# A change to a kernel

A Trainium2 kernel in raw Bass. Each change is traced through the code before it is run; then its result is given, and at the end why.

## The inputs

The reference program's inputs, by name, type and shape:

~~~text
L0_attn_h: float32 [4, 1024, 128]
L0_attn_ln_w: float32 [2, 128]
L0_attn_ln_b: float32 [2, 128]
L0_attn_Wk: float32 [2, 128, 128]
L0_attn_Wv: float32 [2, 128, 128]
L0_attn_Wr: float32 [2, 128, 128]
L0_attn_Wo: float32 [2, 128, 128]
L0_ffn_router_w: float32 [128, 8]
L0_ffn_router_b: float32 [8]
L0_ffn_w_c_fc: float32 [8, 128, 512]
L0_ffn_b_c_fc: float32 [8, 1, 512]
L0_ffn_w_gate: float32 [8, 128, 512]
L0_ffn_b_gate: float32 [8, 1, 512]
L0_ffn_w_c_proj: float32 [8, 512, 128]
L0_ffn_b_c_proj: float32 [8, 1, 128]
~~~

## The kernel

This version passes the check below. Parts that the changes do not touch are left out, as marked.

~~~python
from contextlib import ExitStack
import numpy as np
import concourse.bass as bass
from concourse import mybir
ALU = mybir.AluOpType
ACT = mybir.ActivationFunctionType
AX = mybir.AxisListType
F32 = mybir.dt.float32
F32R = mybir.dt.float32r
BF16 = mybir.dt.bfloat16
U32 = mybir.dt.uint32
P = 128
B, T, L = 4, 1024, 2
TILES = T // P
HT = TILES // 2
HALF = HT * P
QUARTERS = 4
QT = TILES // QUARTERS
E, K, H = 8, 2, 512
HC = H // P
CAP = int(1.2 * K * T // E)
COLS = CAP + CAP % 2
PART = 104
PARTS = 3
SLOTS = PART * PARTS
GROUPS = -(-E * SLOTS // (4 * P))
ROWS = GROUPS * 4 * P
POINTS = E * HC
FAR = float(1 << 20)
EPS = 1e-5
DECAY = 0.95
assert CAP <= COLS <= SLOTS and L == 2 and K == 2
RING = 4
OUT_RING = 3
SLOT_RING = 3
TENSOR_HEAD = [("turn", 0, 0), ("kvr", 0, 0), ("turn", 0, 1), ("kvr", 0, 1), ("out", 0, 0), ("out", 0, 1),
# ... lines 37 to 40 left out
SCALAR_HEAD = [("turned", 0, 0), ("high", 0, 0), ("kr", 0, 0), ("turned", 0, 1), ("high", 1, 0), ("kr", 0, 1),
# ... lines 42 to 45 left out
VECTOR_HEAD = [("stats", 0, 0), ("stats", 0, 1), ("norm", 0, 0), ("norm", 0, 1), ("mix", 0, 0), ("mix", 0, 1),
# ... lines 47 to 53 left out
POOL_HEAD = [("rstd", 0, 0), ("rstd", 0, 1), ("low", 0, 0), ("low", 1, 0), ("rstd", 0, 2), ("rstd", 0, 3),
# ... lines 55 to 59 left out
FILL = {("weights", 0, 0): 12, ("turn", 0, 0): 5, ("kvr", 0, 0): 5, ("kvr", 0, 1): 1, ("turn", 0, 2): 11,
        ("kvr", 0, 2): 4, ("kvr", 0, 3): 1, ("turn", 0, 4): 3, ("turn", 0, 5): 6, ("turn", 1, 2): 9, ("kvr", 1, 2): 2,
        ("kvr", 1, 3): 2, ("slots", 0, 0): 10}
TENSOR_MIX = {9: [("turn", 0)], 10: [("kvr", 0)], 12: [("turn", 1)], 13: [("kvr", 1)], 14: [("out", 0)],
              17: [("out", 1)], 18: [("turn", 2)], 20: [("kvr", 2)], 21: [("turn", 3)], 22: [("kvr", 3)],
              24: [("out", 2)], 26: [("out", 3)]}
TENSOR_ROUTE = {2: [("turn", 4)], 3: [("turn", 5)], 4: [("logits", 0)], 5: [("logits", 1)], 8: [("count", 0)]}
SCALAR_MIX = {9: [("turned", 0)], 10: [("kr", 0)], 12: [("turned", 1)], 13: [("kr", 1)], 19: [("turned", 2)],
              20: [("kr", 2)], 21: [("turned", 3)], 23: [("kr", 3)]}
SCALAR_ROUTE = {2: [("turned", 4)], 4: [("turned", 5)], 6: [("lead", 0)]}
VECTOR_MIX = {6: [("norm", 0)], 9: [("norm", 1)], 11: [("mix", 0)], 14: [("mix", 1)], 15: [("add", 0), ("stats", 2)],
# ... lines 71 to 73 left out
VECTOR_AHEAD = {27: [("stats", 0)], 31: [("stats", 1)]}
VECTOR_ROUTE = {0: [("norm", 4)], 1: [("norm", 5)], 4: [("top", 0)], 5: [("top", 1), ("choice", 0)], 8: [("rows", 0)]}
VECTOR_COMBINE = {10: [("gather_sum", 1, 0)], 13: [("final_norm", 1, 0)], 29: [("gather_sum", 1, 1)],
                  31: [("final_norm", 1, 1)], 3: [("gather_sum", 2, 2)], 6: [("final_norm", 2, 2)],
                  7: [("gather_sum", 2, 3)], 9: [("final_norm", 2, 3)]}
VECTOR_COMBINE_LAST = {3: [("gather_sum", 2, 2)], 6: [("final_norm", 2, 2)], 7: [("gather_sum", 2, 3)],
# ... lines 80 to 82 left out
POOL_MIX = {15: [("rstd", 2)], 17: [("rstd", 3)], 26: [("rstd", 4)], 31: [("rstd", 5)]}
POOL_AHEAD = {28: [("rstd", 0)], 31: [("rstd", 1)]}
POOL_ROUTE = {6: [("shares", 0)]}
SCATTER_FROM = 9
GATHERS = {**{p: (2, 12 + p) for p in range(0, 4)}, **{p: (1, p - 4) for p in range(4, 9)},
           **{p: (1, p - 20) for p in range(25, 32)}}
GATHERS_LAST = {**{p: (2, 12 + p) for p in range(0, 4)}, **{p: (1, p - 4) for p in range(4, 20)}}
POOL_COMBINE = {10: [(1, 0)], 29: [(1, 1)], 3: [(2, 2)], 7: [(2, 3)]}
POOL_COMBINE_LAST = {3: [(2, 2)], 7: [(2, 3)], 10: [(1, 0)], 14: [(1, 1)], 18: [(1, 2)], 22: [(1, 3)]}
OUT_STORES = {0: [(2, 1), (2, 2)], 1: [(2, 3)], 2: [(1, 0)]}
OUT_STORES_LAST = {0: [(2, 1), (2, 2)], 1: [(2, 3)], 2: [(1, 0)], 3: [(1, 1)], 4: [(1, 2)], 5: [(1, 3)]}
PROJECTIONS = ({1: (0,), 2: (1,), 3: (2,)}, {2: (0,), 3: (1, 2)})
SLOT_TURNS = {6: (0, 3), 18: (0, 4), 28: (1, 0), 29: (1, 1), 30: (1, 2)}
VECTOR_TAIL = [("gather_sum", 0), ("gather_sum", 1), ("gather_sum", 2), ("final_norm", 0), ("gather_sum", 3),
               ("final_norm", 1), ("final_norm", 2), ("final_norm", 3)]
def nth(b, per, k):
    return b * per + k
def step(b, n):
    return nth(b, 4, n + 1) if n < 4 else nth(b, 2, n - 3)
def mixed_by(b):
    return 4 * (max(b, 1) + 1)
def banks_between(b):
    return 2 if b < 2 else 1
def stored(b, i):
    return len([c for c in range(E * (b + 1)) if c % OUT_RING == i])
def later(b):
    return b > 0
def time_mix_moe(nc, h, ln_w, ln_b, Wk, Wv, Wr, Wo, router_w, router_b, w_fc, b_fc, w_gate, b_gate,
                 w_proj, b_proj, out):
    with ExitStack() as ctx:
        def sb(name, shape, dt=F32):
            return ctx.enter_context(nc.sbuf_tensor(name, shape, dt))
        def sem(name):
            return ctx.enter_context(nc.semaphore(name))
        ident = sb("ident", [P, P])
        upto = sb("upto", [P, P], BF16)
        ones = sb("ones", [P, P], BF16)
        decay = sb("decay", [P, HALF])
        power = sb("power", [P, HT])
        expert_id = sb("expert_id", [P, TILES * K * E])
        expert_base = sb("expert_base", [P, TILES * K * E])
        lnw_sb = sb("lnw_sb", [P, L])
        lnb_sb = sb("lnb_sb", [P, L])
        w_mix = sb("w_mix", [P, 4 * L, P])
        router_sb = sb("router_sb", [P, E])
        rbias_sb = sb("rbias_sb", [P, E])
        fc_hi = sb("fc_hi", [P, E, H], F32R)
        fc_lo = sb("fc_lo", [P, E, H], F32R)
        gate_hi = sb("gate_hi", [P, E, H], F32R)
        gate_lo = sb("gate_lo", [P, E, H], F32R)
        proj_sb = sb("proj_sb", [P, E, HC, P])
        bfc_sb = sb("bfc_sb", [P, E, HC])
        bgate_sb = sb("bgate_sb", [P, E, HC])
        bproj_sb = sb("bproj_sb", [P, E, P])
# ... lines 137 to 141 left out
        shifted = sb("shifted", [P, 2, 3, TILES])
        rstd = sb("rstd", [P, 2, 3, TILES])
# ... lines 144 to 146 left out
        x_ln = sb("x_ln", [P, RING, TILES, P])
# ... lines 148 to 153 left out
        share = sb("share", [P, RING, TILES, K])
# ... lines 155 to 166 left out
        hidden = sb("hidden", [P, 2, HC, SLOTS])
        o_sb = sb("o_sb", [PART, OUT_RING, PARTS, P])
        picked = sb("picked", [P, TILES, K, P])
        w_raw = picked[:, 0:L * 2, :, :].rearrange("p (w l) k d -> p (w l k) d", l=L)
        w_in = prod[:, :, :, :].rearrange("p r c s -> p r (c s)")[:, :, 0:2 * H]
        y_stats = sb("y_stats", [P, TILES, 6])
        y_moments = sb("y_moments", [P, TILES, 2])
        y_shifted = sb("y_shifted", [P, TILES])
        y_rstd = sb("y_rstd", [P, TILES])
        pair = [[ctx.enter_context(nc.psum_tensor(f"pair{i}{n}", [P, 512], F32)) for n in "gh"] for i in range(2)]
        ps_o = ctx.enter_context(nc.psum_tensor("ps_o", [P, 512], F32))
        bank = [ctx.enter_context(nc.psum_tensor(f"bank{i}", [P, 512], F32)) for i in range(3)]
        def mix_banks(b, n):
            if banks_between(b) == 2 and n % 2:
                return pair[0][0], pair[0][1], pair[1][0]
            return bank
        def out_bank(b, n):
            if b >= 2:
                return bank[1 + n % 2]
            return pair[1][1] if b == 0 and n % 2 else ps_o
        def route_banks(b):
            return (pair[1][1],) * 3 if b == 0 else bank
        def route_turned(b):
            return picked[:, HT:TILES, :, :].rearrange("p j k d -> p (j k d)") if b == 0 else normT
        slot_rows = nc.dram_tensor("slot_rows", [ROWS, P], F32, kind="Internal").ap()
        expert_rows = [nc.dram_tensor(f"expert_rows{i}", [E * SLOTS, P], F32, kind="Internal").ap()
# ... lines 193 to 243 left out
        slots_copied = sem("slots_copied")
        weights_high = sem("weights_high")
        weights_split = sem("weights_split")
        g_made = sem("g_made")
        h_made = sem("h_made")
        g_copied = sem("g_copied")
        prod_made = sem("prod_made")
        hidden_made = sem("hidden_made")
        o_made = sem("o_made")
        o_copied = sem("o_copied")
        o_stored = [sem(f"o_stored{i}") for i in range(OUT_RING)]
        gathered = [sem(f"gathered{q}") for q in range(QUARTERS)]
        part_made = sem("part_made")
        y_made = sem("y_made")
        y_stats_made = sem("y_stats_made")
        y_moments_made = sem("y_moments_made")
        y_shifted_made = sem("y_shifted_made")
        y_rstd_made = sem("y_rstd_made")
        y_normed = sem("y_normed")
        out_stored = [sem(f"out_stored{q}") for q in range(QUARTERS)]
        h_view = h.rearrange("b (j p) d -> b p j d", p=P)
        out_view = out.rearrange("b (j p) d -> b p j d", p=P)
        slot_view = slot_rows.rearrange("(g j p) d -> g p j d", p=P, j=4)
        expert_view = [rows.rearrange("(e i p) d -> e p i d", i=PARTS, p=PART) for rows in expert_rows]
        block = ctx.enter_context(nc.Block())
        @block.sync
        def _(sp):
            def load_x(b):
                if b >= 2:
                    sp.wait_ge(normed_made[1], nth(b - 2, 2, 2))
                sp.dma_start(x_in[:, b % 2, :, :], h_view[b]).then_inc(x_loaded[b % 2], 16)
            def load_expert(e):
                if e >= 2:
                    sp.wait_ge(weights_split, e - 1)
                sp.dma_start(w_in[:, e % 2, 0:H], w_gate[e]).then_inc(expert_weights_in[e % 2], 16)
                sp.dma_start(w_in[:, e % 2, H:2 * H], w_fc[e]).then_inc(expert_weights_in[e % 2], 16)
            def load_slots(b, groups):
                for g in groups:
                    if g == 0:
                        sp.wait_ge(scattered, nth(b, 16 * TILES * K, 16 * TILES * K))
                        if later(b):
                            sp.wait_ge(slots_turned, nth(b - 1, GROUPS, GROUPS))
                        else:
                            sp.wait_ge(rows_zeroed, 16 * GROUPS)
                    elif g >= SLOT_RING:
                        sp.wait_ge(slots_turned, nth(b, GROUPS, g - SLOT_RING + 1))
                    sp.dma_start(slot_x[:, g % SLOT_RING, :, :], slot_view[g]).then_inc(slots_loaded[g], 16)
            def store_expert(b, e):
                if e == 0 and b >= 2:
                    for q in range(QUARTERS):
                        sp.wait_ge(gathered[q], nth(b - 2, 16 * K * QT, 16 * K * QT))
                sp.wait_ge(o_copied, nth(b, E, e + 1))
                i = (b * E + e) % OUT_RING
                sp.dma_start(expert_view[b % 2][e], o_sb[:, i, :, :]).then_inc(o_stored[i], 16)
            def store_out(b, q):
                sp.wait_ge(y_normed, nth(b, QUARTERS, q + 1))
                sp.dma_start(out_view[b][:, QT * q:QT * q + QT, :],
                             picked[:, QT * q:QT * q + QT, 0, :]).then_inc(out_stored[q], 16)
            def period(b):
                for e in range(E):
                    if e == 5 and b + 1 < B:
                        load_slots(b + 1, range(SLOT_RING))
                    store_expert(b, e)
                    if e == 1 and b + 3 < B:
                        load_x(b + 3)
                    for behind, q in (OUT_STORES if b + 1 < B else OUT_STORES_LAST).get(e, ()):
                        if b >= behind:
                            store_out(b - behind, q)
                    if e == 5 and b + 1 < B:
                        load_slots(b + 1, range(SLOT_RING, GROUPS))
            load_x(0)
            for i, w in ((2, Wr), (3, Wo)):
                sp.dma_start(w_raw[:, L * i:L * i + L, :], w.rearrange("l e d -> e l d")).then_inc(mix_weights_in, 16)
            load_expert(0)
            load_expert(1)
            load_x(1)
            sp.dma_start(router_sb[:, :], router_w).then_inc(router_in, 16)
            sp.dma_start(rbias_sb[:, :], router_b.partition_broadcast(P)).then_inc(router_in, 16)
            sp.wait_ge(zeroed, 1)
            for g in range(GROUPS):
                sp.dma_start(slot_view[g], slot_x[:, 0, :, :]).then_inc(rows_zeroed, 16)
            load_expert(2)
            load_expert(3)
            with nc.allow_non_contiguous_dma("per-feature columns"):
                sp.dma_start(bfc_sb[:, :, :], b_fc.rearrange("e a (c p) -> p e (a c)", p=P)).then_inc(small_in, 16)
                sp.dma_start(bgate_sb[:, :, :], b_gate.rearrange("e a (c p) -> p e (a c)", p=P)).then_inc(small_in, 16)
            for e in range(4, E):
                load_expert(e)
            sp.dma_start(bproj_sb[:, :, :], b_proj.rearrange("e a d -> (e a d)").partition_broadcast(P))\
              .then_inc(bproj_in, 16)
            for e in range(E):
                sp.dma_start(proj_sb[:, e, :, :], w_proj[e].rearrange("(c p) d -> p c d", p=P)).then_inc(proj_in, 16)
            load_x(2)
            load_slots(0, range(GROUPS))
            for b in range(B):
                period(b)
            for q in range(QUARTERS):
                store_out(B - 1, q)
            for q in range(QUARTERS):
                sp.wait_ge(out_stored[q], nth(B, 16, 0))
        @block.tensor
        def _(pe):
            def fill(stage, b, n, ps):
                for _ in range(FILL.get((stage, b, n), 0)):
                    nc.tensor.matmul(ps[:, :].rearrange("p (j d) -> p j d", d=P), ones[:, :],
                                     ones[:, :].rearrange("p (o d) -> p o d", o=1).to_broadcast([P, 4, P]),
                                     start=True, stop=True)
            def turn(b, n):
                last = n // 4
                between = banks_between(b)
                if not last and step(b, n) > between:
# ... lines 355 to 371 left out
                for j in range(HT):
                    mm = nc.tensor.transpose(ps[:, P * j:P * j + P], source[:, HT * (n % 2) + j, :], ident[:, :])
                mm.then_inc(turned_ps[last], 1)
            def kvr(b, n):
                half = slice(HALF * (n % 2), HALF * (n % 2) + HALF)
# ... lines 377 to 403 left out
            def out(b, n):
# ... lines 405 to 414 left out
                for j in range(HT):
                    mm = nc.tensor.matmul(out_bank(b, n)[:, P * j:P * j + P],
                                          mixed[:, HALF * (n % 2) + P * j:HALF * (n % 2) + P * j + P],
                                          w_mix[:, 3 * L + n // 2, :], start=True, stop=True)
                mm.then_inc(out_made, 1)
            def logits(b, half):
                pe.wait_ge(router_in, 16 * 2)
# ... lines 422 to 429 left out
                for j in range(HT):
                    t = HT * half + j
                    mm = nc.tensor.matmul(route_banks(b)[2][:, E * t:E * t + E], route_turned(b)[:, P * t:P * t + P],
                                          router_sb[:, :], start=True, stop=True)
                mm.then_inc(logits_made, 1)
            def count(b, _):
                if later(b):
# ... lines 437 to 451 left out
                for j in range(TILES):
                    mm = nc.tensor.matmul(counts[:, :, 1, :], ones[:, :],
                                          chosen[:, j:j + 1, 0, :].to_broadcast([P, TILES, E]),
                                          start=False, stop=(j == TILES - 1), skip_group_check=True)
                mm.then_inc(counts_made, 1)
            stages = {"turn": turn, "kvr": kvr, "out": out, "logits": logits, "count": count}
            def turn_slots(b, g):
                mixed = min(step(b + 1, 3), 4 * B)
                if g == 0:
                    pe.wait_ge(r_copied, mixed)
                    pe.wait_ge(turned_sb[1], step(b, 5))
                if g == 1:
                    pe.wait_ge(k_copied, mixed)
                    pe.wait_ge(x_added, mixed - 1)
                    pe.wait_ge(rows_made, b + 1)
                if g == 2:
                    pe.wait_ge(kv_made, mixed)
                    pe.wait_ge(x_added, mixed)
                    pe.wait_ge(logits_copied, nth(b, 2, 2))
                if g < 2 and later(b):
                    pe.wait_ge(slots_copied, nth(b - 1, GROUPS, 4 + g))
                if g >= 3:
                    pe.wait_ge(slots_copied, nth(b, GROUPS, g - 2))
                if g == 3 and b + 1 < B:
                    pe.wait_ge(turned_sb[1], step(b + 1, 5))
                if g == 4 and b + 1 < B:
                    pe.wait_ge(rows_made, b + 2)
                if g == 4 and b + 2 < B:
                    pe.wait_ge(x_added, step(b + 2, 0))
                fill("slots", b, g, bank[g % 3])
                pe.wait_ge(slots_loaded[g], nth(b, 16, 16))
                for j in range(4):
                    mm = nc.tensor.transpose(bank[g % 3][:, P * j:P * j + P], slot_x[:, g % SLOT_RING, j, :],
                                             ident[:, :])
                mm.then_inc(slots_turned, 1)
            def hidden_pair(b, e, j):
                c = e * HC + j
                cols = slice(e * SLOTS, e * SLOTS + COLS)
                chunk = slice(P * j, P * j + P)
                if j == 0:
                    pe.wait_ge(slots_copied, nth(b, GROUPS, (e * SLOTS + COLS - 1) // (4 * P) + 1))
                    if not later(b):
                        pe.wait_ge(weights_split, e + 1)
# ... lines 495 to 500 left out
                for which, (hi, lo, made) in enumerate(((gate_hi, gate_lo, g_made), (fc_hi, fc_lo, h_made))):
                    ps = pair[c % 2][which][:, 0:COLS]
                    nc.tensor.matmul(ps, hi[:, e, chunk], slotT_hi[:, cols], start=True, stop=False)
                    nc.tensor.matmul(ps, hi[:, e, chunk], slotT_lo[:, cols], start=False, stop=False)
                    nc.tensor.matmul(ps, lo[:, e, chunk], slotT_hi[:, cols], start=False, stop=True).then_inc(made, 1)
            def project(b, e, part):
                if part == 0:
                    pe.wait_ge(hidden_made, nth(b, 2 * E, 2 * e + 2))
                    if e or later(b):
                        pe.wait_ge(o_copied, nth(b, E, e))
                if not later(b) and e == 0 and part == 0:
                    pe.wait_ge(proj_in, 16 * E)
                    pe.wait_ge(x_added, step(1, 3))
                for c in range(HC):
                    mm = nc.tensor.matmul(ps_o[0:PART, P * part:P * part + P],
                                          hidden[:, e % 2, c, PART * part:PART * part + PART], proj_sb[:, e, c, :],
                                          start=(c == 0), stop=(c == HC - 1))
                if part == PARTS - 1:
                    mm.then_inc(o_made, 1)
            def period(b):
                for point in range(POINTS):
                    e, j = divmod(point, HC)
                    hidden_pair(b, e, j)
                    if b + 1 < B:
                        for name, n in TENSOR_ROUTE.get(point, ()):
                            stages[name](b + 1, n)
                    if e > 0:
                        for part in PROJECTIONS[b + 2 < B].get(j, ()):
                            project(b, e - 1, part)
                    if point == 1 and b > 0:
                        for part in range(PARTS):
                            project(b - 1, E - 1, part)
                    if point in SLOT_TURNS:
                        ahead, g = SLOT_TURNS[point]
                        if b + ahead < B:
                            turn_slots(b + ahead, g)
                    if b + 2 < B:
                        for name, n in TENSOR_MIX.get(point, ()):
                            stages[name](b + 2, n)
            pe.wait_ge(consts_made, 6)
            fill("weights", 0, 0, ps_o)
            pe.wait_ge(mix_weights_in, 16 * 4)
            for i in range(4 * L):
                mm = nc.tensor.transpose(pair[0][i // 4][:, P * (i % 4):P * (i % 4) + P], w_raw[:, i, :], ident[:, :])
            mm.then_inc(weights_turned, 1)
            for name, b, n in TENSOR_HEAD:
                stages[name](b, n)
            for g in range(3):
                turn_slots(0, g)
            for b in range(B):
                period(b)
            for part in range(PARTS):
                project(B - 1, E - 1, part)
        @block.scalar
        def _(act):
            def turned(b, n):
                half = n % 2
                last = n // 4
                act.wait_ge(turned_ps[last], step(b, n))
                if last and later(b):
                    act.wait_ge(r_made, mixed_by(b) - 1 + half)
                elif not last and step(b, n) > 2:
                    act.wait_ge(r_made, step(b, n) - 2)
                if n < 2 and b >= 2:
                    act.wait_ge(logits_made, nth(b - 1, 2, half + 1))
                if last and not later(b):
                    act.wait_ge(weights_turned, 1)
                tokens = slice(HALF * half, HALF * half + HALF)
                if not last:
                    nc.scalar.activation(normT[:, tokens], mix_banks(b, n)[0][:, :], ACT.Identity,
                                         bias=lnb_sb[:, n // 2:n // 2 + 1],
                                         scale=lnw_sb[:, n // 2:n // 2 + 1]).then_inc(turned_sb[0], 1)
                else:
                    nc.scalar.activation(route_turned(b)[:, tokens], route_banks(b)[0][:, :], ACT.Copy)\
                      .then_inc(turned_sb[1], 1)
# ... lines 576 to 590 left out
            def lead(b, _):
                act.wait_ge(gap_made, nth(b, 1, 1))
                if later(b):
                    act.wait_ge(share_made, nth(b - 1, 1, 1))
                nc.scalar.activation(gap_t[:, :], gap[:, :], ACT.Tanh, scale=0.5).then_inc(gap_turned, 1)
            stages = {"turned": turned, "kr": kr, "lead": lead}
            def copy_slots(b, g):
                act.wait_ge(slots_turned, nth(b, GROUPS, g + 1))
                if later(b):
                    act.wait_ge(h_made, nth(b - 1, POINTS, HC * min(E, (4 * P * (g + 1) - 1) // SLOTS + 1)))
                nc.scalar.activation(slotT_hi[:, 4 * P * g:4 * P * g + 4 * P], bank[g % 3][:, :], ACT.Copy)\
                  .then_inc(slots_high, 1)
            def high(e, _):
                act.wait_ge(expert_weights_in[e % 2], 32 * (e // 2 + 1))
                nc.scalar.activation(gate_hi[:, e, :], w_in[:, e % 2, 0:H], ACT.Copy)
                nc.scalar.activation(fc_hi[:, e, :], w_in[:, e % 2, H:2 * H], ACT.Copy).then_inc(weights_high, 1)
            def gate_copy(b, e, j):
                c = e * HC + j
                act.wait_ge(g_made, nth(b, POINTS, c + 1))
                if c == 0 and not later(b):
                    act.wait_ge(small_in, 16 * 2)
                if c >= 2 or later(b):
                    act.wait_ge(prod_made, nth(b, POINTS, c - 1))
                nc.scalar.activation(gate_s[:, c % 2, :], pair[c % 2][0][:, 0:COLS], ACT.Identity,
                                     bias=bgate_sb[:, e, j:j + 1]).then_inc(g_copied, 1)
            def silu(b, e, i):
                act.wait_ge(prod_made, nth(b, POINTS, e * HC + 2 * i + 2))
                if e >= 2 or later(b):
                    act.wait_ge(o_made, nth(b, E, e - 1))
                nc.scalar.activation(hidden[:, e % 2, 2 * i:2 * i + 2, 0:COLS], prod[:, e % 2, 2 * i:2 * i + 2, :],
                                     ACT.Silu).then_inc(hidden_made, 1)
            stages["high"] = high
            def period(b):
                for point in range(POINTS):
                    e, j = divmod(point, HC)
                    gate_copy(b, e, j)
                    if j == 0 and e > 0:
                        silu(b, e - 1, 1)
                    if point == 0 and b > 0:
                        silu(b - 1, E - 1, 1)
                    if j == 2:
                        silu(b, e, 0)
                    if b + 1 < B:
                        for name, n in SCALAR_ROUTE.get(point, ()):
                            stages[name](b + 1, n)
                    if point in SLOT_TURNS:
                        ahead, g = SLOT_TURNS[point]
                        if b + ahead < B:
                            copy_slots(b + ahead, g)
                    if b + 2 < B:
                        for name, n in SCALAR_MIX.get(point, ()):
                            stages[name](b + 2, n)
# ... lines 643 to 663 left out
        def _(dve):
            def source_of(b, n):
                return (x_in, x_mid, x_in)[n // 2][:, b % 2, :, :]
# ... lines 667 to 682 left out
            def norm_of(b, n):
# ... lines 684 to 688 left out
                if last and b >= RING:
                    dve.wait_ge(y_made, nth(b - RING, QUARTERS, QUARTERS))
                dve.wait_ge(moments_made[last], step(b, n))
                dst = x_ln[:, b % RING, :, :] if last else normed
# ... lines 693 to 696 left out
            def skip_sum(b, _):
                dve.wait_ge(x_added, step(b, 1))
                dve.wait_ge(normed_made[0], step(b, 1))
                nc.vector.tensor_tensor(x_in[:, b % 2, :, :], x_in[:, b % 2, :, :], x_mid[:, b % 2, :, :], ALU.add)\
                  .then_inc(skip_made, 1)
            def mix(b, n):
# ... lines 703 to 716 left out
                nc.vector.scalar_tensor_tensor(mixed[:, lo:hi], mixed[:, lo:hi], 1.0, kv_sb[:, lo:hi],
                                               ALU.add, ALU.mult).then_inc(mixed_made, 1)
            def add(b, n):
                layer, half = divmod(n, 2)
                tiles = slice(HT * half, HT * half + HT)
# ... lines 722 to 733 left out
            def slots_low(b, g):
                cols = slice(4 * P * g, 4 * P * g + 4 * P)
                dve.wait_ge(slots_high, nth(b, GROUPS, g + 1))
                nc.vector.tensor_tensor(slotT_lo[:, cols], bank[g % 3][:, :], slotT_hi[:, cols].bitcast(F32),
                                        ALU.subtract).then_inc(slots_copied, 1)
            def top(b, half):
                tiles = range(HT * half, HT * half + HT)
                dve.wait_ge(router_in, 16 * 2)
                dve.wait_ge(logits_made, nth(b, 2, half + 1 if later(b) else 2))
                if later(b):
                    dve.wait_ge(top_index_made, nth(b - 1, 2, half + 1))
                nc.vector.tensor_tensor(logit[:, HT * half:HT * half + HT, :],
                                        route_banks(b)[2][:, HT * E * half:HT * E * half + HT * E]
                                        .rearrange("p (j e) -> p j e", e=E),
                                        rbias_sb[:, :].rearrange("p (o e) -> p o e", o=1).to_broadcast([P, HT, E]),
                                        ALU.add).then_inc(logits_copied, 1)
                dve.wait_ge(logits_copied, nth(b, 2, half + 1))
                if later(b):
# ... lines 752 to 781 left out
            def rows(b, _):
# ... lines 783 to 786 left out
                nc.vector.scalar_tensor_tensor(row_in[:, :], counts, float(CAP), expert_base[:, :],
                                               ALU.min, ALU.add).then_inc(rows_step, 1)
                nc.vector.tensor_scalar(row_far[:, :], counts, float(CAP), FAR, ALU.is_gt, ALU.mult)\
                  .then_inc(rows_step, 1)
                dve.wait_ge(rows_step, nth(b, 5, 2))
                nc.vector.tensor_tensor(row_both[:, 0, :, :], row_in[:, :].rearrange("p (c e) -> p c e", e=E),
                                        picks, ALU.mult).then_inc(rows_step, 1)
                nc.vector.tensor_tensor(row_far[:, :], row_far[:, :], row_in[:, :], ALU.add).then_inc(rows_step, 1)
                dve.wait_ge(rows_step, nth(b, 5, 4))
                nc.vector.tensor_tensor(row_both[:, 1, :, :], row_far[:, :].rearrange("p (c e) -> p c e", e=E),
                                        picks, ALU.mult).then_inc(rows_step, 1)
                dve.wait_ge(rows_step, nth(b, 5, 5))
                nc.vector.tensor_reduce(row_f[:, :, :].rearrange("p w c -> p (w c)"),
# ... lines 800 to 802 left out
                if b >= RING:
                    for q in range(QUARTERS):
                        dve.wait_ge(gathered[q], nth(b - RING, 16 * K * QT, 16 * K * QT))
                if later(b):
                    dve.wait_ge(scattered, nth(b - 1, 16 * TILES * K, 16 * TILES * K))
                nc.vector.tensor_copy(row_from[:, b % RING, :], row_f[:, 0, :])
                nc.vector.tensor_copy(row_to[:, :], row_f[:, 1, :]).then_inc(rows_made, 1)
            stages = {"stats": stats_of, "norm": norm_of, "mix": mix, "skip_sum": skip_sum, "add": add, "top": top,
                      "choice": choice, "rows": rows}
            def gather_sum(b, q):
                dve.wait_ge(gathered[q], nth(b, 16 * K * QT, 16 * K * QT))
                dve.wait_ge(share_made, nth(b, 1, 1))
                for j in range(QT * q, QT * q + QT):
                    i = nc.vector.scalar_tensor_tensor(picked[:, j, 0, :], picked[:, j, 0, :],
                                                       share[:, b % RING, j, 0:1],
                                                       x_ln[:, b % RING, j, :], ALU.mult, ALU.add)
                i.then_inc(part_made, 1)
                dve.wait_ge(part_made, nth(b, QUARTERS, q + 1))
                for j in range(QT * q, QT * q + QT):
                    i = nc.vector.scalar_tensor_tensor(picked[:, j, 1, :], picked[:, j, 1, :],
                                                       share[:, b % RING, j, 1:2],
                                                       picked[:, j, 0, :], ALU.mult, ALU.add)
                i.then_inc(y_made, 1)
                dve.wait_ge(y_made, nth(b, QUARTERS, q + 1))
                for j in range(QT * q, QT * q + QT):
                    i = nc.vector.bn_stats(y_stats[:, j, :], picked[:, j, 1, :])
                i.then_inc(y_stats_made, 1)
                dve.wait_ge(y_stats_made, nth(b, QUARTERS, q + 1))
                for j in range(QT * q, QT * q + QT):
                    i = nc.vector.bn_aggr(y_moments[:, j, :], y_stats[:, j, :])
                i.then_inc(y_moments_made, 1)
            def final_norm(b, q):
                dve.wait_ge(y_rstd_made, nth(b, QUARTERS, q + 1))
                dve.wait_ge(y_moments_made, nth(b, QUARTERS, q + 1))
                for j in range(QT * q, QT * q + QT):
                    i = nc.vector.tensor_scalar(picked[:, j, 0, :], picked[:, j, 1, :], y_moments[:, j, 0:1],
                                                y_rstd[:, j:j + 1], ALU.subtract, ALU.mult)
                i.then_inc(y_normed, 1)
            combine_stages = {"gather_sum": gather_sum, "final_norm": final_norm}
            def product(b, e, j):
                c = e * HC + j
                dve.wait_ge(h_made, nth(b, POINTS, c + 1))
                dve.wait_ge(g_copied, nth(b, POINTS, c + 1))
                if c == 0 and not later(b):
                    dve.wait_ge(weights_split, E)
                if j == 0 and (e >= 2 or later(b)):
                    dve.wait_ge(hidden_made, nth(b, 2 * E, 2 * e - 2))
                nc.vector.scalar_tensor_tensor(prod[:, e % 2, j, :], pair[c % 2][1][:, 0:COLS], bfc_sb[:, e, j:j + 1],
                                               gate_s[:, c % 2, :], ALU.add, ALU.mult).then_inc(prod_made, 1)
            def copy_out(b, e):
                dve.wait_ge(o_made, nth(b, E, e + 1))
                dve.wait_ge(bproj_in, 16)
                c = b * E + e
                if c >= OUT_RING:
                    dve.wait_ge(o_stored[c % OUT_RING], 16 * (c // OUT_RING))
                nc.vector.tensor_tensor(o_sb[:, c % OUT_RING, :, :],
                                        ps_o[0:PART, 0:PARTS * P].rearrange("p (i d) -> p i d", d=P),
                                        bproj_sb[0:PART, e:e + 1, :].to_broadcast([PART, PARTS, P]), ALU.add)\
                  .then_inc(o_copied, 1)
            def period(b):
                for point in range(POINTS):
                    e, j = divmod(point, HC)
                    if j == 0 and e > 1:
                        copy_out(b, e - 2)
                    if point in (0, 2) and b > 0:
                        copy_out(b - 1, E - 2 + point // 2)
                    product(b, e, j)
                    if point in SLOT_TURNS:
                        ahead, g = SLOT_TURNS[point]
                        if b + ahead < B:
                            slots_low(b + ahead, g)
                    for name, behind, q in (VECTOR_COMBINE if b + 1 < B else VECTOR_COMBINE_LAST).get(point, ()):
                        if b >= behind:
                            combine_stages[name](b - behind, q)
                    if b + 1 < B:
                        for name, n in VECTOR_ROUTE.get(point, ()):
                            stages[name](b + 1, n)
                    if b + 2 < B:
                        for name, n in VECTOR_MIX.get(point, ()):
                            stages[name](b + 2, n)
                    if b + 3 < B:
                        for name, n in VECTOR_AHEAD.get(point, ()):
                            stages[name](b + 3, n)
            nc.vector.memset(decay[:, :], DECAY).then_inc(vector_consts, 1)
            nc.vector.memset(hidden[:, :, :, :], 0.0).then_inc(vector_consts, 1)
            dve.wait_ge(vector_consts, 2)
            for name, b, n in VECTOR_HEAD:
                stages[name](b, n)
            for g in range(3):
                slots_low(0, g)
            for b in range(B):
                period(b)
            copy_out(B - 1, E - 2)
            copy_out(B - 1, E - 1)
            for name, q in VECTOR_TAIL:
                combine_stages[name](B - 1, q)
        @block.gpsimd
        def _(pool):
            def rstd_of(b, n):
                norm, half = divmod(n, 2)
                r, last = b % 2, n // 4
                tiles = slice(HT * half, HT * half + HT)
                pool.wait_ge(moments_made[last], step(b, n))
                nc.gpsimd.tensor_scalar(shifted[:, r, norm, tiles],
                                        moments[:, r, norm, tiles, 1:2].rearrange("p j o -> p (j o)"),
                                        EPS, None, ALU.add).then_inc(shifted_made[last], 1)
                pool.wait_ge(shifted_made[last], step(b, n))
                nc.gpsimd.tensor_tensor(rstd[:, r, norm, tiles], shifted[:, r, norm, tiles], power[:, :], ALU.pow)\
                  .then_inc(rstd_made[last], 1)
            def shares(b, _):
                pool.wait_ge(gap_turned, nth(b, 1, 1))
                if b >= RING:
                    pool.wait_ge(y_made, nth(b - RING, QUARTERS, QUARTERS))
                nc.gpsimd.tensor_scalar(share[:, b % RING, :, 0:1].rearrange("p j o -> p (j o)"), gap_t[:, :], 0.5, 0.5,
                                        ALU.mult, ALU.add)
                nc.gpsimd.tensor_scalar(share[:, b % RING, :, 1:2].rearrange("p j o -> p (j o)"), gap_t[:, :],
                                        -0.5, 0.5, ALU.mult, ALU.add).then_inc(share_made, 1)
            def scatter(b, c):
                if c == 0:
                    pool.wait_ge(rows_made, nth(b, 1, 1))
                    pool.wait_ge(normed_made[1], step(b, 5))
                    if later(b):
                        for g in range(GROUPS):
                            pool.wait_ge(slots_loaded[g], nth(b - 1, 16, 16))
                    else:
                        pool.wait_ge(rows_zeroed, 16 * GROUPS)
                nc.gpsimd.indirect_dma_start(
                    out=slot_rows, out_offset=bass.IndirectOffsetOnAxis(ap=row_to[:, c:c + 1], axis=0),
                    in_=x_ln[:, b % RING, c // K, :], in_offset=None, bounds_check=ROWS - 1, oob_is_err=False)\
                  .then_inc(scattered, 16)
            def scatter_tile(b, j):
                for c in range(K * j, K * j + K):
                    scatter(b, c)
            def low(e, _):
                pool.wait_ge(weights_high, e + 1)
                nc.gpsimd.tensor_tensor(gate_lo[:, e, :], w_in[:, e % 2, 0:H], gate_hi[:, e, :].bitcast(F32),
                                        ALU.subtract)
                nc.gpsimd.tensor_tensor(fc_lo[:, e, :], w_in[:, e % 2, H:2 * H], fc_hi[:, e, :].bitcast(F32),
                                        ALU.subtract).then_inc(weights_split, 1)
            stages = {"low": low, "rstd": rstd_of, "shares": shares, "scatter": scatter_tile}
            def gather(b, c):
                j, k = divmod(c, K)
                q = j // QT
                if c == 0:
                    for i in range(OUT_RING):
                        pool.wait_ge(o_stored[i], 16 * stored(b, i))
                    if not later(b):
                        pool.wait_ge(weights_turned, 1)
                        pool.wait_ge(logits_made, 2)
                if later(b) and c % (K * QT) == 0:
                    pool.wait_ge(out_stored[q], nth(b, 16, 0))
                nc.gpsimd.indirect_dma_start(
                    out=picked[:, j, k, :], out_offset=None, in_=expert_rows[b % 2],
                    in_offset=bass.IndirectOffsetOnAxis(ap=row_from[:, b % RING, c:c + 1], axis=0),
                    bounds_check=E * SLOTS - 1, oob_is_err=False).then_inc(gathered[q], 16)
            def final_rstd(b, q):
                tiles = slice(QT * q, QT * q + QT)
                pool.wait_ge(y_moments_made, nth(b, QUARTERS, q + 1))
                if later(b):
                    pool.wait_ge(y_normed, nth(b, QUARTERS, 0))
                nc.gpsimd.tensor_scalar(y_shifted[:, tiles],
                                        y_moments[:, tiles, 1:2].rearrange("p j o -> p (j o)"),
                                        EPS, None, ALU.add).then_inc(y_shifted_made, 1)
                pool.wait_ge(y_shifted_made, nth(b, QUARTERS, q + 1))
                nc.gpsimd.tensor_tensor(y_rstd[:, tiles], y_shifted[:, tiles], power[:, 0:QT], ALU.pow)\
                  .then_inc(y_rstd_made, 1)
            def pace(b, point):
                if nth(b, POINTS, point):
                    pool.wait_ge(prod_made, nth(b, POINTS, point))
            def period(b):
                gathers, rstds = (GATHERS, POOL_COMBINE) if b + 1 < B else (GATHERS_LAST, POOL_COMBINE_LAST)
                for point in range(POINTS):
                    if point in gathers and b >= gathers[point][0]:
                        pace(b, point)
                        gather(b - gathers[point][0], gathers[point][1])
                    if b + 1 < B and 0 <= point - SCATTER_FROM < K * TILES:
                        pace(b, point)
                        scatter(b + 1, point - SCATTER_FROM)
                    for behind, q in rstds.get(point, ()):
                        if b >= behind:
                            final_rstd(b - behind, q)
                    if b + 1 < B:
                        for name, n in POOL_ROUTE.get(point, ()):
                            stages[name](b + 1, n)
                    if b + 2 < B:
                        for name, n in POOL_MIX.get(point, ()):
                            stages[name](b + 2, n)
                    if b + 3 < B:
                        for name, n in POOL_AHEAD.get(point, ()):
                            stages[name](b + 3, n)
            nc.gpsimd.memset(slot_x[:, 0, :, :], 0.0).then_inc(zeroed, 1)
            nc.gpsimd.memset(ident[:, :], 0.0).then_inc(pool_consts, 1)
            nc.gpsimd.memset(ones[:, :], 1.0).then_inc(consts_made, 1)
            nc.gpsimd.memset(power[:, :], -0.5).then_inc(consts_made, 1)
            nc.gpsimd.memset(upto[:, :], 1.0).then_inc(pool_consts, 1)
            pool.wait_ge(pool_consts, 2)
            nc.gpsimd.affine_select(out=ident[:, :], in_=ident[:, :], compare_op=ALU.not_equal, fill=1.0, base=0,
                                    pattern=[[-1, P]], channel_multiplier=1).then_inc(consts_made, 1)
            nc.gpsimd.affine_select(out=upto[:, :], in_=upto[:, :], compare_op=ALU.is_ge, fill=0.0, base=0,
                                    pattern=[[1, P]], channel_multiplier=-1).then_inc(consts_made, 1)
            nc.gpsimd.iota(expert_id[:, :], pattern=[[0, TILES * K], [1, E]], base=0, channel_multiplier=0,
                           allow_small_or_imprecise_dtypes=True).then_inc(consts_made, 1)
            nc.gpsimd.iota(expert_base[:, :], pattern=[[0, TILES * K], [SLOTS, E]], base=-1, channel_multiplier=0,
                           allow_small_or_imprecise_dtypes=True).then_inc(consts_made, 1)
            pool.wait_ge(consts_made, 6)
            for name, b, n in POOL_HEAD:
                stages[name](b, n)
            for b in range(B):
                period(b)
            for c in range(K * TILES):
                gather(B - 1, c)
            for q in range(QUARTERS):
                final_rstd(B - 1, q)
_INPUTS = ["L0_attn_h", "L0_attn_ln_w", "L0_attn_ln_b", "L0_attn_Wk", "L0_attn_Wv", "L0_attn_Wr", "L0_attn_Wo",
           "L0_ffn_router_w", "L0_ffn_router_b", "L0_ffn_w_c_fc", "L0_ffn_b_c_fc", "L0_ffn_w_gate",
           "L0_ffn_b_gate", "L0_ffn_w_c_proj", "L0_ffn_b_c_proj"]
def kernel(**inputs):
    import concourse.bacc as bacc
    from concourse.bass_utils import run_bass_kernel_spmd
    nc = bacc.Bacc("TRN2", target_bir_lowering=False, num_devices=1)
    arrays, args = {}, []
    for name in _INPUTS:
        a = np.ascontiguousarray(inputs[name])
        arrays[f"in_{name}"] = a
        args.append(nc.dram_tensor(f"in_{name}", a.shape, mybir.dt.from_np(a.dtype), kind="ExternalInput").ap())
    args.append(nc.dram_tensor("out_0", (B, T, P), F32, kind="ExternalOutput").ap())
# ... lines 1029 to 1032 left out
~~~

## The check

Each version is built for the chip and then run in the instruction-level simulator with its race detector on. The run must end, and the outputs must be finite and agree with the reference within bounds. A version can fail by a data race, a semaphore race, a deadlock, NaN or inf, wrong values, a read of memory that it has not written, or a refusal by the build. The simulator fills memory that was never written with NaN and refuses most reads of bytes that still belong to an earlier tile. The race detector takes semaphore waits and drains, with what follows from them, as order. Queue order serves between TensorE's matmuls and transposes, except in the row-tile case below; on another engine it does not order a compute instruction's write after an earlier compute instruction's read, whatever the distance. It also counts as data races, when nothing orders them, two engines on one PSUM bank and 32-partition quadrant, reads included; two matmuls from different row tiles of one tiling mode into one bank and quadrant; and two Pool instructions in which different Q7 cores both read or both write the same 16 partitions, the cores being counted from each operand's start partition. A wait on an engine's compute instruction covers its earlier compute instructions. Most reads of SBUF or PSUM bytes last written under another tensor's name are refused, padding included.

## Change 1, to the kernel above

~~~diff
--- before.py
+++ after.py
@@ -93,8 +93,6 @@
 OUT_STORES_LAST = {0: [(2, 1), (2, 2)], 1: [(2, 3)], 2: [(1, 0)], 3: [(1, 1)], 4: [(1, 2)], 5: [(1, 3)]}
 PROJECTIONS = ({1: (0,), 2: (1,), 3: (2,)}, {2: (0,), 3: (1, 2)})
 SLOT_TURNS = {6: (0, 3), 18: (0, 4), 28: (1, 0), 29: (1, 1), 30: (1, 2)}
-VECTOR_TAIL = [("gather_sum", 0), ("gather_sum", 1), ("gather_sum", 2), ("final_norm", 0), ("gather_sum", 3),
-               ("final_norm", 1), ("final_norm", 2), ("final_norm", 3)]
 def nth(b, per, k):
     return b * per + k
 def step(b, n):
@@ -118,7 +116,7 @@
         upto = sb("upto", [P, P], BF16)
         ones = sb("ones", [P, P], BF16)
         decay = sb("decay", [P, HALF])
-        power = sb("power", [P, HT])
+        power = sb("power", [P, TILES])
         expert_id = sb("expert_id", [P, TILES * K * E])
         expert_base = sb("expert_base", [P, TILES * K * E])
         lnw_sb = sb("lnw_sb", [P, L])
@@ -253,6 +251,8 @@
         o_copied = sem("o_copied")
         o_stored = [sem(f"o_stored{i}") for i in range(OUT_RING)]
         gathered = [sem(f"gathered{q}") for q in range(QUARTERS)]
+        gathered_tile = [sem(f"gathered_tile{j}") for j in range(QT)]
+        tile_step = sem("tile_step")
         part_made = sem("part_made")
         y_made = sem("y_made")
         y_stats_made = sem("y_stats_made")
@@ -337,8 +337,9 @@
             load_slots(0, range(GROUPS))
             for b in range(B):
                 period(b)
-            for q in range(QUARTERS):
+            for q in range(QUARTERS - 1):
                 store_out(B - 1, q)
+            store_out(B - 1, QUARTERS - 1)
             for q in range(QUARTERS):
                 sp.wait_ge(out_stored[q], nth(B, 16, 0))
         @block.tensor
@@ -517,6 +518,17 @@
                                           start=(c == 0), stop=(c == HC - 1))
                 if part == PARTS - 1:
                     mm.then_inc(o_made, 1)
+            def project_last():
+                b, e = B - 1, E - 1
+                pe.wait_ge(o_copied, nth(b, E, e))
+                for c in range(HC):
+                    if c % 2 == 0:
+                        pe.wait_ge(hidden_made, nth(b, 2 * E, 2 * e + 1 + c // 2))
+                    for part in range(PARTS):
+                        mm = nc.tensor.matmul(ps_o[0:PART, P * part:P * part + P],
+                                              hidden[:, e % 2, c, PART * part:PART * part + PART], proj_sb[:, e, c, :],
+                                              start=(c == 0 and part == 0), stop=(c == HC - 1), skip_group_check=True)
+                mm.then_inc(o_made, 1)
             def period(b):
                 for point in range(POINTS):
                     e, j = divmod(point, HC)
@@ -549,8 +561,7 @@
                 turn_slots(0, g)
             for b in range(B):
                 period(b)
-            for part in range(PARTS):
-                project(B - 1, E - 1, part)
+            project_last()
         @block.scalar
         def _(act):
             def turned(b, n):
@@ -859,6 +870,20 @@
                                         ps_o[0:PART, 0:PARTS * P].rearrange("p (i d) -> p i d", d=P),
                                         bproj_sb[0:PART, e:e + 1, :].to_broadcast([PART, PARTS, P]), ALU.add)\
                   .then_inc(o_copied, 1)
+            def gather_sum_tiles(b, q):
+                for n in range(QT):
+                    j = QT * q + n
+                    dve.wait_ge(gathered_tile[n], 16 * K)
+                    nc.vector.scalar_tensor_tensor(picked[:, j, 0, :], picked[:, j, 0, :], share[:, b % RING, j, 0:1],
+                                                   x_ln[:, b % RING, j, :], ALU.mult, ALU.add).then_inc(tile_step, 1)
+                    dve.wait_ge(tile_step, 3 * n + 1)
+                    nc.vector.scalar_tensor_tensor(picked[:, j, 1, :], picked[:, j, 1, :], share[:, b % RING, j, 1:2],
+                                                   picked[:, j, 0, :], ALU.mult, ALU.add).then_inc(tile_step, 1)
+                    dve.wait_ge(tile_step, 3 * n + 2)
+                    nc.vector.bn_stats(y_stats[:, j, :], picked[:, j, 1, :]).then_inc(tile_step, 1)
+                    dve.wait_ge(tile_step, 3 * n + 3)
+                    i = nc.vector.bn_aggr(y_moments[:, j, :], y_stats[:, j, :])
+                i.then_inc(y_moments_made, 1)
             def period(b):
                 for point in range(POINTS):
                     e, j = divmod(point, HC)
@@ -894,8 +919,11 @@
                 period(b)
             copy_out(B - 1, E - 2)
             copy_out(B - 1, E - 1)
-            for name, q in VECTOR_TAIL:
-                combine_stages[name](B - 1, q)
+            for q in range(QUARTERS - 1):
+                gather_sum(B - 1, q)
+            gather_sum_tiles(B - 1, QUARTERS - 1)
+            for q in range(QUARTERS):
+                final_norm(B - 1, q)
         @block.gpsimd
         def _(pool):
             def rstd_of(b, n):
@@ -907,7 +935,7 @@
                                         moments[:, r, norm, tiles, 1:2].rearrange("p j o -> p (j o)"),
                                         EPS, None, ALU.add).then_inc(shifted_made[last], 1)
                 pool.wait_ge(shifted_made[last], step(b, n))
-                nc.gpsimd.tensor_tensor(rstd[:, r, norm, tiles], shifted[:, r, norm, tiles], power[:, :], ALU.pow)\
+                nc.gpsimd.tensor_tensor(rstd[:, r, norm, tiles], shifted[:, r, norm, tiles], power[:, 0:HT], ALU.pow)\
                   .then_inc(rstd_made[last], 1)
             def shares(b, _):
                 pool.wait_ge(gap_turned, nth(b, 1, 1))
@@ -954,18 +982,19 @@
                 nc.gpsimd.indirect_dma_start(
                     out=picked[:, j, k, :], out_offset=None, in_=expert_rows[b % 2],
                     in_offset=bass.IndirectOffsetOnAxis(ap=row_from[:, b % RING, c:c + 1], axis=0),
-                    bounds_check=E * SLOTS - 1, oob_is_err=False).then_inc(gathered[q], 16)
-            def final_rstd(b, q):
-                tiles = slice(QT * q, QT * q + QT)
-                pool.wait_ge(y_moments_made, nth(b, QUARTERS, q + 1))
+                    bounds_check=E * SLOTS - 1, oob_is_err=False)\
+                  .then_inc(gathered_tile[j % QT] if b + 1 == B and q + 1 == QUARTERS else gathered[q], 16)
+            def final_rstd(b, q, quarters=1):
+                tiles = slice(QT * q, QT * (q + quarters))
+                pool.wait_ge(y_moments_made, nth(b, QUARTERS, q + quarters))
                 if later(b):
                     pool.wait_ge(y_normed, nth(b, QUARTERS, 0))
                 nc.gpsimd.tensor_scalar(y_shifted[:, tiles],
                                         y_moments[:, tiles, 1:2].rearrange("p j o -> p (j o)"),
                                         EPS, None, ALU.add).then_inc(y_shifted_made, 1)
-                pool.wait_ge(y_shifted_made, nth(b, QUARTERS, q + 1))
-                nc.gpsimd.tensor_tensor(y_rstd[:, tiles], y_shifted[:, tiles], power[:, 0:QT], ALU.pow)\
-                  .then_inc(y_rstd_made, 1)
+                pool.wait_ge(y_shifted_made, nth(b, QUARTERS, q + 1) if quarters == 1 and q + 1 < QUARTERS or b + 1 < B else nth(b, QUARTERS, 1 if quarters > 1 else 2))
+                nc.gpsimd.tensor_tensor(y_rstd[:, tiles], y_shifted[:, tiles], power[:, 0:QT * quarters], ALU.pow)\
+                  .then_inc(y_rstd_made, quarters)
             def pace(b, point):
                 if nth(b, POINTS, point):
                     pool.wait_ge(prod_made, nth(b, POINTS, point))
@@ -1011,8 +1040,8 @@
                 period(b)
             for c in range(K * TILES):
                 gather(B - 1, c)
-            for q in range(QUARTERS):
-                final_rstd(B - 1, q)
+            final_rstd(B - 1, 0, QUARTERS - 1)
+            final_rstd(B - 1, QUARTERS - 1)
 _INPUTS = ["L0_attn_h", "L0_attn_ln_w", "L0_attn_ln_b", "L0_attn_Wk", "L0_attn_Wv", "L0_attn_Wr", "L0_attn_Wo",
            "L0_ffn_router_w", "L0_ffn_router_b", "L0_ffn_w_c_fc", "L0_ffn_b_c_fc", "L0_ffn_w_gate",
            "L0_ffn_b_gate", "L0_ffn_w_c_proj", "L0_ffn_b_c_proj"]
~~~

### Trace

1. The diff, hunk by hunk. Constants: TILES = 8, HT = 4, QT = 2, QUARTERS = 4, K = 2, E = 8, HC = 4, B = 4, PART = 104, PARTS = 3.
- `VECTOR_TAIL` is removed.
- `power` grows from [128, 4] to [128, 8].
- New semaphores `gathered_tile[0..1]` and `tile_step`.
- Sync tail: `store_out(3, 0..2)`, then `store_out(3, 3)`; the final waits on `out_stored[q]` stay.
- New `project_last`: `ps_o`, `hidden[:, 1]`, `proj_sb[:, 7]`, waits on `o_copied` and `hidden_made`, increments `o_made`.
- TensorE tail calls `project_last()` in place of three `project` calls.
- New `gather_sum_tiles`: `picked`, `share`, `x_ln`, `y_stats`, `y_moments`, `gathered_tile`, `tile_step`, `y_moments_made`.
- Vector tail: `gather_sum(3, 0..2)`, `gather_sum_tiles(3, 3)`, `final_norm(3, 0..3)`.
- `rstd_of` reads `power[:, 0:HT]`.
- `gather` redirects its increment for b = 3, q = 3; `final_rstd` gains `quarters`.
- Pool tail: `final_rstd(3, 0, 3)`, then `final_rstd(3, 3)`.

2. `power`. `memset(power[:, :], -0.5)` covers all 8 columns and is ordered by `pool.wait_ge(consts_made, 6)`. `rstd_of` reads 4 columns against 4 tiles; `final_rstd(3, 0, 3)` reads `0:6` against tiles 0:6. Shapes agree; growth is 16 bytes a partition.

3. `project_last`, waits. `o_copied >= nth(3, 8, 7) = 31` means `copy_out(3, 6)` has read `ps_o`. `hidden_made` gets two increments per expert; `silu(b, e, i)` writes chunks `2*i:2*i+2`. At c = 0 the wait is 48 + 15 = 63, the increment of `silu(3, 7, 0)`, which writes chunks 0 and 1. At c = 2 it is 64, `silu(3, 7, 1)`, chunks 2 and 3. The ScalarE tail is left out, but the old `project(3, 7, 0)` waited for 64, so that value is reached. Is a chunk read before its write? c = 0, 1 need chunks 0, 1 (63); c = 2, 3 need 2, 3 (64). No.

4. `project_last`, accumulation. Three groups now interleave in the bank `ps_o`, on partitions 0:104, columns 0:128, 128:256, 256:384. `start=(c == 0 and part == 0)` is true once. The Trainium skill, "PSUM — Partial Sum Buffer", states that a first matmul clears the written-bits of the whole bank on the quadrants it writes, and that later groups on disjoint columns then overwrite at their first matmul; it warns that disjoint partitions alone would not do. All three parts write the same four quadrants and disjoint columns. So c = 0, parts 1 and 2 overwrite, and c = 1..3 add. `skip_group_check=True` is set. The single `o_made` increment sits on the last matmul (c = 3, part 2), giving 32, which `copy_out(3, 7)` waits for; the same page states that matmuls complete in program order. The removed `project` calls carried `hidden_made >= 64` and `o_copied >= 31`, both retained.

5. Gather counts. For b = 3, c = 12..15 give (j, k) = (6,0), (6,1), (7,0), (7,1), q = 3, so `gathered_tile[0]` gets 32 from tile 6 and `gathered_tile[1]` 32 from tile 7. The wait `16 * K` = 32 is each semaphore's full count. `gathered[3]` now ends at 192. Does any wait need 256? `store_expert` waits for batch b - 2 ≤ 1 (128); `rows` waits only for `b >= RING`, never true; `gather_sum(3, 3)` is no longer called. Batch 3 is gathered only in the tail, since `GATHERS_LAST` gathers b - 1 or b - 2. Nothing hangs here.

6. `gather_sum_tiles(3, 3)`. `tile_step` runs 1, 2, 3 for n = 0 and 4, 5, 6 for n = 1, matching `3 * n + 1..3`. Each read of `picked[:, j, 0]`, `picked[:, j, 1]`, `y_stats[:, j]` follows its wait. The `share_made` wait is missing, but `gather_sum(3, 0)` earlier on VectorE waited for `share_made >= 4`. The `y_moments_made` increment on tile 7's `bn_aggr` covers tile 6's, giving 16. `y_made`, `part_made`, `y_stats_made` end at 15; the `y_made` waits outside `gather_sum` are under `b >= RING` and never run.

7. Write after read on `y_moments[:, 6:8]`. Earlier readers are `final_norm(2, 3)` on VectorE and the add of `final_rstd(2, 3)` on Pool. `final_norm(2, 3)` waited for `y_rstd_made`, so the Pool read lies behind it, and later VectorE waits (`part_made`, `tile_step`) cover `final_norm(2, 3)` itself. `y_stats[:, 6:8]`, read by `bn_aggr` of batch 2, is covered the same way. The gather's write of `picked` keeps `out_stored[3] >= 48` at c = 12.

8. `final_rstd` wait expression. It parses as `(quarters == 1 and q + 1 < 4) or b + 1 < 4`. For b ≤ 2 the value is unchanged. Before the tail `y_shifted_made` = 12. Call (3, 0, 3): waits `y_moments_made >= 15`, `y_normed >= 12`; the add makes 13; the wait is `nth(3, 4, 1)` = 13; the pow raises `y_rstd_made` by 3, from 12 to 15. Call (3, 3): `y_moments_made >= 16`; the add makes 14; the wait is `nth(3, 4, 2)` = 14; `y_rstd_made` = 16. `final_norm` waits 13, 14, 15, 16; 13 and 14 are met by the one jump to 15, after the pow that wrote tiles 0:6. One producer meets each. Whether the builder limits a compute increment to 1 is not in the printed lines; the Trainium skill, "Trainium Kernel Development and Optimization", lists compute semaphores as incrementing by 1, so `then_inc(y_rstd_made, 3)` remains an open risk.

9. Order between consecutive Pool instructions. The old tail ran add(q), wait, pow(q), wait on `y_moments_made`, add(q+1). Now pow(0:6) is followed by add(6:8) and pow(6:8). They touch disjoint columns of `y_shifted` and `y_rstd`; all operands start at partition 0, so each Q7 core keeps its own 16 partitions. Both pows read `power` with the same cores, and the wait for 14 covers the first pow. Overwriting `y_rstd` after batch 2's reads is closed by `y_normed >= 12`; overwriting `y_shifted` after batch 2's pow reads follows from the same wait, since `final_norm(2, 3)` waited on that pow.

10. Deadlock. VectorE reaches 15 after three `gather_sum` calls and 16 after `gather_sum_tiles`, needing only gathers, which Pool issues before `final_rstd`. Gathers need `o_stored` (after `copy_out(3, 7)`) and `out_stored[q] >= 48`, all ahead of the tail. `final_norm` gives `y_normed` 13..16; `store_out` waits those values in unchanged order. `final_norm(3, 3)` writes `picked[:, 6:8, 0]` after reads covered by `y_moments_made >= 16`. No cycle forms.

11. Weighing. No race, miscount or cycle follows from the printed lines. The riskiest new access is the interleaved accumulation in `ps_o`, closed by `start=(c == 0 and part == 0)` with disjoint columns on the same quadrants; next is the increment of 3, closed in counting by waits 13 to 15 but open as to the builder. The forecast is a pass.

Verdict before the run: it passes the check (chance of passing: 80 in 100).

### Result

The version passed the check. It also gave the right result on a Trainium2 chip.

## Why change 1 passed

A near version failed with a data race:

~~~text
PsumBankConflict: PSUM bank conflict (core 0): DVE READ(ps_o) and the earlier PE WRITE(ps_o) both use PSUM bank 4, partitions 0-31, and nothing orders them: the earlier instruction is PE instruction #1643 and engine DVE is only synchronized with PE instructions through #1641.
Prior Instruction I-2382 :  PE Matmult out=[dt.float32@ps_o_set+256:[[512, 104], [1, 128]]] in=[dt.float32@proj_sb_set+3968:[[4096, 128], [1, 128]], dt.float32@hidden_set+2392:[[2496, 128], [1, 104]]] start_tensor_calc=False stop_tensor_calc=True tile_size=(128, 128) tile_position=(0, 0)  update:S[o_made]++1
[cut]
~~~

From that version to this one (the hunks that bear on the fault; 3 others are left out):

~~~diff
--- before.py
+++ after.py
@@ -535,6 +529,5 @@
                                               hidden[:, e % 2, c, PART * part:PART * part + PART], proj_sb[:, e, c, :],
                                               start=(c == 0 and part == 0), stop=(c == HC - 1), skip_group_check=True)
-                        if c == HC - 1:
-                            mm.then_inc(o_made, 1)
+                mm.then_inc(o_made, 1)
             def period(b):
                 for point in range(POINTS):
@@ -878,13 +871,4 @@
                                         bproj_sb[0:PART, e:e + 1, :].to_broadcast([PART, PARTS, P]), ALU.add)\
                   .then_inc(o_copied, 1)
-            def copy_last():
-                b, e = B - 1, E - 1
-                c = b * E + e
-                for part in range(PARTS):
-                    dve.wait_ge(o_made, nth(b, E, e + 1 + part))
-                    if part == 0:
-                        dve.wait_ge(o_stored[c % OUT_RING], 16 * (c // OUT_RING))
-                    nc.vector.tensor_tensor(o_sb[:, c % OUT_RING, part, :], ps_o[0:PART, P * part:P * part + P],
-                                            bproj_sb[0:PART, e, :], ALU.add).then_inc(o_copied, 1)
             def gather_sum_tiles(b, q):
                 for n in range(QT):
@@ -935,5 +919,5 @@
                 period(b)
             copy_out(B - 1, E - 2)
-            copy_last()
+            copy_out(B - 1, E - 1)
             for q in range(QUARTERS - 1):
                 gather_sum(B - 1, q)
~~~

The riskiest place is `project_last`, where three accumulation groups interleave in the one bank `ps_o`. The sums hold through `start=(c == 0 and part == 0)` on disjoint columns 0:128, 128:256 and 256:384. The order holds through the single `mm.then_inc(o_made, 1)` after both loops. It sits on the last matmul (c = 3, part 2) and gives 32, the value `copy_out(B - 1, E - 1)` waits for, so VectorE reads the bank only after every write.

The near version had `if c == HC - 1:` over the increment, giving 32, 33, 34, and `copy_last` waited `nth(b, E, e + 1 + part)` per part. Its first read, columns 0:128, started at 32 while parts 1 and 2 could still be writing. The message names a write at `ps_o_set+256` with `stop_tensor_calc=True`, part 2's last matmul, #1643, with DVE synchronized only through #1641. That is two instructions earlier, so the reader is likely part 0's copy.

The rule is in the message: two engines on one bank and quadrant need an order. The Trainium skill, "PSUM — Partial Sum Buffer", states the same for trn2: disjoint columns still collide, raising an error and mostly returning wrong data. No chip run of the near version is shown.

The trace in hindsight. Step 4 decided it: one `o_made` increment on the last matmul, 32, awaited by `copy_out(3, 7)`. It argued this from matmul completion order and did not name the bank rule that makes a per-part increment unsafe. The counts recompute: 31, 63 and 64 in step 3; 192 and 128 in step 5; 13, 14, 15, 16 in step 8. Step 3 rested on the left-out ScalarE tail for 64 and said so. The doubt in step 8 over `then_inc(y_rstd_made, quarters)` with 3 is settled: the build accepted it, the simulator passed, and the chip run gave the right result.

To carry over. When several matmul groups share one PSUM bank and quadrant, check that the reading engine's wait covers the last matmul into that bank, not only the one that finishes the columns it reads, unless the later matmuls wait for that read.
